# A change to a kernel

A Trainium2 kernel in raw Bass. Each change is traced through the code before it is run; then its result is given, and at the end why.

## The inputs

The reference program's inputs, by name, type and shape:

~~~text
x: float32 [64, 128, 128]
adj: float32 [128, 128]
L0_gnn_Wg0: float32 [128, 128]
L0_gnn_bg0: float32 [128]
L0_gnn_Wg1: float32 [128, 128]
L0_gnn_bg1: float32 [128]
L0_gnn_Wih: float32 [4, 512, 128]
L0_gnn_Whh: float32 [4, 512, 128]
L0_gnn_bih: float32 [4, 512]
L0_gnn_bhh: float32 [4, 512]
L1_gnn_W: float32 [128, 384]
~~~

## The kernel

This version passes the check below. Parts that the changes do not touch are left out, as marked.

~~~python
from contextlib import ExitStack
import concourse.bass as bass
from concourse import mybir
class Turn:
    def __init__(self, number, register=None, stride=0):
        self.number, self.register, self.stride = number, register, stride
    def times(self, per, plus=0):
        fixed = self.number * per + plus
        return fixed if self.register is None else self.register * (self.stride * per) + fixed
    def ring(self, size, later=0):
        return (self.number + later) % size
def turns(engine, first, loop_from, loop_to, last, unroll):
    for n in range(first, loop_from):
        yield Turn(n)
    with engine.Fori(0, (loop_to - loop_from + 1) // unroll) as i:
        for u in range(unroll):
            yield Turn(loop_from + u, i, unroll)
    for n in range(loop_to + 1, last + 1):
        yield Turn(n)
class Step:
    def __init__(self, p, k, stream, start, done, forgets):
        self.p, self.k, self.stream, self.start, self.done, self.forgets = p, k, stream, start, done, forgets
        self.first, self.last = k == 0, k == p - 1
def gnn_lstm_attention(nc, x, adj, Wg0, bg0, Wg1, bg1, Wih, Whh, bih, bhh, Wqkv, out):
    F32, F32R = mybir.dt.float32, mybir.dt.float32r
    ALU, ACT, AX_X = mybir.AluOpType, mybir.ActivationFunctionType, mybir.AxisListType.X
    B, T, D = x.shape
    SKIPS = Wih.shape[0]
    HEADS, HD = 4, D // 4
    EPS = 1e-5
    MASKED = -3e38
    GB = 4
    GC = GB * T
    NG = B // GB
    BANK = 512
    GATE_I, GATE_F, GATE_G, GATE_O = range(4)
    FIRST_STEP = (GATE_I, GATE_G, GATE_O)
    LATER_STEP = (GATE_F, GATE_I, GATE_G, GATE_O)
    VW = 64
    TILE_GRAPHS = {1: 4, 2: 8, 3: 8, 4: 16}
    WINDOWS = {p: T // p for p in TILE_GRAPHS}
    COLS = {p: TILE_GRAPHS[p] * WINDOWS[p] for p in TILE_GRAPHS}
    PAIRS = {p: B // (2 * TILE_GRAPHS[p]) for p in TILE_GRAPHS}
# ... lines 44 to 48 left out
    ALL_STEPS = total
    PAIR_GROUPS = 2 * TILE_GRAPHS[SKIPS] // GB
    WEIGHT_LOADS = 7
    SPARE = 4
    def seen(n):
        return n + SPARE
    ctx = ExitStack()
    with ctx:
        def sb(name, shape, dt=F32):
            return ctx.enter_context(nc.sbuf_tensor(name, shape, dt))
        def sem(name):
            return ctx.enter_context(nc.semaphore(name))
        counters = []
        def counter(name):
            counters.append(sem(name))
            return counters[-1]
        bank = ctx.enter_context(nc.psum_tensor("bank", [128, 8, BANK], F32))
# ... lines 66 to 72 left out
        state_lo = sb("state_lo", [D, 2, BANK], F32R)
        ident = sb("ident", [128, 128])
# ... lines 75 to 77 left out
        w0 = sb("w0", [D, D])
# ... lines 79 to 90 left out
        def part(region, at, n):
            return region[:, at * BANK:(at + n) * BANK].rearrange("p (n c) -> p n c", c=BANK)
# ... lines 93 to 98 left out
        w_nat = early[:, 11 * BANK:18 * BANK]
        w_half = part(early, 18, 2)
# ... lines 101 to 127 left out
        AX, H0, U, H1 = range(4)
        GATES_AT = 4
        TRANSPOSES, K_AND_V, Q, SCORES, PROB_T, WEIGHED = 0, 1, 2, 3, 5, 6
        carrier = sem("carrier")
        adj_in = sem("adj_in")
        weights_in = sem("weights_in")
        lstm_in = sem("lstm_in")
        consts_made = sem("consts_made")
        setup_mm = sem("setup_mm")
        setup_out = sem("setup_out")
        mask_made = sem("mask_made")
        bsum_made = sem("bsum_made")
        wt_made = sem("wt_made")
        wt_half = counter("wt_half")
        wt_hi = sem("wt_hi")
        wt_lo = counter("wt_lo")
        x_in = [sem(f"x_in_{n}") for n in "01"]
        ax_made = counter("ax_made")
        ax_out = counter("ax_out")
        h0_made = counter("h0_made")
        h0_biased = counter("h0_biased")
# ... lines 149 to 153 left out
        h1_hi = counter("h1_hi")
        h1_lo = counter("h1_lo")
        gate_made = [counter(f"gate_made_{g}") for g in "ifgo"]
        gate_active = [counter(f"gate_active_{g}") for g in "ifgo"]
# ... lines 158 to 161 left out
        state_hi_made = counter("state_hi_made")
        state_lo_made = counter("state_lo_made")
# ... lines 164 to 182 left out
        scores_made = counter("scores_made")
        masked_made = counter("masked_made")
# ... lines 185 to 194 left out
        def graph_turns(engine):
            return turns(engine, 0, 4, NG - 1, NG + 3, 2)
        def attention_turns(engine):
            return turns(engine, 0, 2, NG - 3, NG + 1, 3)
        def exists(turn, back=0):
            return 0 <= turn.number - back < NG
        def slot_exists(g, b, back):
            return 0 <= g.number * GB + b - back < B
        def ring_back(g, b, back):
            n = g.number * GB + b - back
            return (n // GB) % 3, n % GB
        def seq_cols(seq, s):
            p = s.p
            tile = seq[:, bass.ds(s.start, TILE_GRAPHS[p] * T)]
            if p == 1:
                return tile
            if T % p == 0:
                return tile.rearrange("d (w p) -> d w p", p=p)[:, :, s.k]
            return tile.rearrange("d (b t) -> d b t", t=T)[:, :, s.k:s.k + p * (WINDOWS[p] - 1) + 1:p]
        def shaped(ap, p):
            ap = ap[:, 0:COLS[p]]
            return ap if T % p == 0 else ap.rearrange("d (b w) -> d b w", w=WINDOWS[p])
        def first_lstm_step(g):
            return Step(1, 0, g.ring(2), g.times(GC, -4 * GC), g.times(1, -3), None)
        def step_of(p, pair, k, stream):
            width = TILE_GRAPHS[p] * T
            return Step(p, k, stream, pair.times(2 * width, stream * width),
                        pair.times(2 * p, STEPS_BEFORE[p] + 2 * k + stream + 1),
                        pair.times(2 * (p - 1), FORGETS_BEFORE[p] + 2 * (k - 1) + stream + 1))
        def step_before(s, pair):
            if s.stream == 1:
                return step_of(s.p, pair, s.k, 0)
            if not s.first:
                return step_of(s.p, pair, s.k - 1, 1)
            if pair.number > 0:
                return step_of(s.p, Turn(pair.number - 1, pair.register, pair.stride), s.p - 1, 1)
            return step_of(s.p - 1, Turn(PAIRS[s.p - 1] - 1), s.p - 2, 1) if s.p > 2 else None
        def lstm_pairs(engine, p):
            yield Turn(0)
            with engine.Fori(0, PAIRS[p] - 1) as i:
                yield Turn(1, i, 1)
        def lstm_phase(engine, lstm_step, attention_slot):
            for p in range(2, SKIPS):
                for pair in lstm_pairs(engine, p):
                    for k in range(p):
                        for stream in (0, 1):
                            lstm_step(step_of(p, pair, k, stream), pair)
            for pair in (Turn(0), Turn(1)):
                for k in range(SKIPS):
                    for stream in (0, 1):
                        lstm_step(step_of(SKIPS, pair, k, stream), pair)
                        if pair.number == 1:
                            slot = 2 * k + stream
                            attention_slot(Turn(slot // GB - 2), slot % GB)
        def transfers(turn, later=0):
            return turn.times(8, 8 * later + 16 - 8 * turn.ring(2, later))
        WT = [("ih", p) for p in range(SKIPS)] + [("hh", p) for p in range(1, SKIPS)]
        def lstm_weights(kind, p):
            return (wih_hi[:, p], wih_lo[:, p]) if kind == "ih" else (whh_hi[:, p - 1], whh_lo[:, p - 1])
        def alone(engine):
            engine.sem_inc(carrier, 1)
        def by_head(ap):
            return ap.rearrange("p (h c) -> p h c", h=HEADS)
        def by_graph(ap):
            return ap.rearrange("p (b c) -> p b c", b=GB)
        def of(n, width=T):
            return slice(n * width, (n + 1) * width)
        block = ctx.enter_context(nc.Block())
        @block.sync
        def _(sp):
            sp.dma_start(adj_nat[:], adj).then_inc(adj_in, 16)
            def load_x(g):
                sp.wait_ge(ax_made, seen(g.times(1, -1)))
                sp.dma_start(by_graph(x_tile[:, g.ring(2)]),
                             x[bass.ds(g.times(GB), GB)].rearrange("b t d -> t b d")).then_inc(x_in[g.ring(2)], 16)
            sp.dma_start(by_graph(x_tile[:, 0]), x[0:GB].rearrange("b t d -> t b d")).then_inc(x_in[0], 16)
            sp.dma_start(b0_rows[:], bg0.rearrange("(o d) -> o d", o=1).broadcast_to([128, D])).then_inc(weights_in, 16)
            sp.dma_start(w0[:], Wg0).then_inc(weights_in, 16)
            sp.dma_start(w1[:], Wg1).then_inc(weights_in, 16)
            sp.dma_start(b1_rows[:], bg1.rearrange("(o d) -> o d", o=1).broadcast_to([128, D])).then_inc(weights_in, 16)
            sp.dma_start(b_in[:, 0], bih.rearrange("p (g k) -> (p g) k", g=4)).then_inc(weights_in, 16)
            sp.dma_start(b_in[:, 1], bhh.rearrange("p (g k) -> (p g) k", g=4)).then_inc(weights_in, 16)
            sp.dma_start(wqkv[:], Wqkv).then_inc(weights_in, 16)
            for s in counters:
                sp.sem_inc(s, SPARE)
            load_x(Turn(1))
            sp.dma_start(w_nat[:, 0:4 * BANK].rearrange("k (n d) -> k n d", d=D),
                         Wih.rearrange("p (g k) d -> k (p g) d", g=4)).then_inc(lstm_in, 16)
            sp.dma_start(w_nat[:, 4 * BANK:7 * BANK].rearrange("k (n d) -> k n d", d=D),
                         Whh[1:SKIPS].rearrange("p (g k) d -> k (p g) d", g=4)).then_inc(lstm_in, 16)
            for g in turns(sp, 2, 2, NG - 1, NG - 1, 2):
                load_x(g)
            sp.wait_ge(h1_lo, seen(NG))
            for g in turns(sp, -2, 2, NG - 3, NG + 1, 3):
                if exists(g, -2):
                    sp.wait_ge(resid_made, seen(g.times(1, 2)))
                    sp.dma_start(by_graph(x_res), x[bass.ds(g.times(GB, 2 * GB), GB)].rearrange("b t d -> t b d")).then_inc(res_in, 16)
                if exists(g, 2):
                    sp.wait_ge(out_made, seen(g.times(1, -1)))
                    sp.dma_start(out[bass.ds(g.times(GB, -2 * GB), GB)].rearrange("b t d -> t b d"),
                                 by_graph(out_tile)).then_inc(stored, 16)
            sp.wait_ge(stored, seen(16 * NG))
        @block.gpsimd
        def _(pool):
            nc.gpsimd.memset(ident[:], 1.0).then_inc(consts_made, 1)
            pool.wait_ge(consts_made, 1)
            nc.gpsimd.affine_select(out=ident[:], in_=ident[:], compare_op=ALU.is_equal, fill=0.0, base=0,
                                    pattern=[[-1, 128]], channel_multiplier=1).then_inc(consts_made, 1)
            nc.gpsimd.memset(eps[:], EPS)
            nc.gpsimd.memset(minus_half[:], -0.5)
            def lstm_step(s, pair=None):
                pool.wait_ge(state_hi_made, seen(s.done))
                alone(pool)
                hi, lo = (seq_cols(seq_hi, s), seq_cols(seq_lo, s)) if s.last else (
                    shaped(state_hi[:, s.stream], s.p), shaped(state_lo[:, s.stream], s.p))
                nc.gpsimd.tensor_tensor(lo, shaped(state[:, s.stream], s.p), hi.bitcast(F32),
                                        ALU.subtract).then_inc(state_lo_made, 1)
                if s.p == SKIPS and pair.number == 0:
                    share = 18 * BANK // (2 * SKIPS)
                    at = 10 * BANK + (2 * s.k + s.stream) * share
                    nc.gpsimd.memset(early[:, at:at + share], 0.0).then_inc(ones_made, 1)
                    if s.last and s.stream == 1:
                        pool.wait_ge(ones_made, 2 * SKIPS)
                        nc.gpsimd.memset(v_aug[:, :, :, :, HD:HD + 1], 1.0).then_inc(ones_made, 1)
            for g in graph_turns(pool):
                if exists(g, 3):
                    pool.wait_ge(h1_hi, seen(g.times(1, -2)))
                    alone(pool)
                    cols = bass.ds(g.times(GC, -3 * GC), GC)
                    nc.gpsimd.tensor_tensor(seq_lo[:, cols], h1[:, g.ring(2, -3)],
                                            seq_hi[:, cols].bitcast(F32), ALU.subtract).then_inc(h1_lo, 1)
                if g.number == 2:
                    for n, (kind, p) in enumerate(WT):
                        hi, lo = lstm_weights(kind, p)
                        pool.wait_ge(wt_hi, n + 1)
                        nc.gpsimd.tensor_tensor(lo, w_half[:, n % 2], hi.bitcast(F32), ALU.subtract).then_inc(wt_lo, 1)
                if exists(g, 4):
                    lstm_step(first_lstm_step(g))
            def inverse_deviation(norm, count):
                pool.wait_ge(mom_made[norm], seen(count))
                nc.gpsimd.tensor_tensor(var_eps[:, norm], moments[:, norm, :, 1], eps[:], ALU.add).then_inc(eps_made[norm], 1)
                pool.wait_ge(eps_made[norm], seen(count))
                nc.gpsimd.tensor_tensor(rstd[:, norm], var_eps[:, norm], minus_half[:], ALU.pow).then_inc(rstd_made[norm], 1)
            def normalize(norm, dst, src, made):
                for b in range(GB):
                    last = nc.gpsimd.tensor_scalar(dst[:, of(b)], src[:, of(b)], rstd[:, norm, b:b + 1],
                                                   shift[:, norm, b:b + 1], ALU.mult, ALU.add)
                last.then_inc(made, 1)
            def attention_slot(g, b):
                if b == 0 and exists(g, -2):
                    if g.number == -2:
                        pool.wait_ge(state_lo_made, seen(STEPS_BEFORE[SKIPS] + 2 * SKIPS))
                    elif g.number == PAIR_GROUPS - 2:
                        pool.wait_ge(state_lo_made, seen(ALL_STEPS))
                    pool.wait_ge(ht_made, seen(g.times(1, 2)))
                    alone(pool)
                    cols = bass.ds(g.times(GC, 2 * GC), GC)
                    nc.gpsimd.tensor_tensor(h_sum, seq_hi[:, cols].bitcast(F32),
                                            seq_lo[:, cols].bitcast(F32), ALU.add).then_inc(hsum_made, 1)
                if b == 1 and exists(g, 2):
                    inverse_deviation(1, g.times(1, -1))
                if b == 2 and exists(g, -2):
                    inverse_deviation(0, g.times(1, 3))
                if slot_exists(g, b, 4):
                    ring, slot = ring_back(g, b, 4)
                    pool.wait_ge(attended_made, seen(g.times(GB, b - 3)))
                    nc.gpsimd.tensor_tensor(y[:, ring, of(slot)], attended[:, b % 2],
                                            x1[:, ring, of(slot)], ALU.add).then_inc(y_made, 1)
                if b == 2 and exists(g, 2):
                    pool.wait_ge(shift_made[1], seen(g.times(1, -1)))
                    pool.wait_ge(stored, seen(g.times(16, -32)))
                    alone(pool)
                    normalize(1, out_tile, y[:, g.ring(3, -2)], out_made)
                if b == 3 and exists(g, -2):
                    pool.wait_ge(shift_made[0], seen(g.times(1, 3)))
                    pool.wait_ge(x1t_made, seen(g.times(1, 0)))
                    if g.number >= 1:
                        pool.wait_ge(y_made, seen(g.times(GB, 0)))
                    alone(pool)
                    normalize(0, x1[:, g.ring(3, 2)], resid, x1_made)
# ... lines 375 to 379 left out
        def _(act):
            def activate(s, gate):
                act.wait_ge(gate_made[gate], seen(s.forgets if gate == GATE_F else s.done))
                n = (s.p - 1) * 4 + gate
                nc.scalar.activation(gates[:, s.stream, gate, 0:COLS[s.p]], bank[:, GATES_AT + gate, 0:COLS[s.p]],
                                     ACT.Tanh, bias=gate_bias[:, n:n + 1],
                                     scale=1.0 if gate == GATE_G else 0.5).then_inc(gate_active[gate], 1)
            def tanh_of_cell(s):
                act.wait_ge(cell_made, seen(s.done))
                nc.scalar.activation(tanh_cell[:, s.stream, 0:COLS[s.p]], cell[:, s.stream, 0:COLS[s.p]],
                                     ACT.Tanh, scale=0.5).then_inc(tanh_made, 1)
            def activate_gates(s, before=None):
                if before and not s.first:
                    tanh_of_cell(before)
                act.wait_ge(state_made, seen(s.done - 2))
                for n, gate in enumerate(FIRST_STEP if s.first else LATER_STEP):
                    activate(s, gate)
                    if before and s.first and n == 0:
                        tanh_of_cell(before)
            for g in graph_turns(act):
                if exists(g):
                    act.wait_ge(ax_made, seen(g.times(1, 1)))
                    act.wait_ge(h0_made, seen(g.times(1, -1)))
                    nc.scalar.activation(ax_sb[:, g.ring(2)], bank[:, AX], ACT.Copy).then_inc(ax_out, 1)
                if exists(g, 1):
                    act.wait_ge(h0_biased, seen(g.times(1, 0)))
                    act.wait_ge(u_made, seen(g.times(1, -2)))
                    nc.scalar.activation(h0[:, g.ring(2, -1)], h0_pre[:, 0], ACT.Relu).then_inc(h0_out, 1)
                if exists(g, 3):
                    act.wait_ge(h1_made, seen(g.times(1, -2)))
                    act.wait_ge(h1_lo, seen(g.times(1, -4)))
                    nc.scalar.activation(h1[:, g.ring(2, -3)], bank[:, H1], ACT.Relu, scale=2.0).then_inc(h1_out, 1)
                if g.number == 2:
                    for n in range(len(WT)):
                        act.wait_ge(wt_made, n + 1)
                        act.wait_ge(wt_lo, seen(n - 1))
                        nc.scalar.activation(w_half[:, n % 2], bank[:, 4 + n % 2], ACT.Copy, scale=0.5).then_inc(wt_half, 1)
                    act.wait_ge(setup_out, 3)
                if exists(g, 4):
                    activate_gates(first_lstm_step(g))
                    tanh_of_cell(first_lstm_step(g))
            def attention_slot(g, b):
                if slot_exists(g, b, 1):
                    m = (b - 1) % 2
                    act.wait_ge(max_made, seen(g.times(GB, b)))
                    act.wait_ge(probt_made, seen(g.times(GB, b - 2)))
                    for h in range(HEADS):
                        last = nc.scalar.activation(by_head(prob[:, m])[:, h], by_head(masked[:, m])[:, h],
                                                    ACT.Exp, bias=neg_max[:, m, h:h + 1])
                    last.then_inc(prob_made, 1)
                if slot_exists(g, b, 2):
                    m = b % 2
                    act.wait_ge(probt_made, seen(g.times(GB, b - 1)))
                    act.wait_ge(weighed_made, seen(g.times(GB, b - 3)))
                    nc.scalar.activation(prob_t[:, m], bank[:, PROB_T], ACT.Copy).then_inc(probt_out, 1)
                if b == 0 and exists(g, -1):
                    act.wait_ge(x1t_made, seen(g.times(1, 2)))
                    act.wait_ge(v_made, seen(g.times(1, 1)))
                    nc.scalar.activation(x1_t, bank[:, TRANSPOSES], ACT.Copy).then_inc(x1t_out, 1)
                if b == 2 and exists(g, -1):
                    nxt = g.ring(3, 1)
                    act.wait_ge(k_made, seen(g.times(1, 2)))
                    if g.number >= 2:
                        act.wait_ge(scores_made, seen(g.times(GB, -4)))
                    act.wait_ge(ones_made, 2 * SKIPS + 1)
                    for h in range(HEADS):
                        rows = of(h, HD)
                        last = nc.scalar.activation(k_exp[rows, nxt, h], bank[rows, K_AND_V], ACT.Copy)
                    last.then_inc(k_spread, 1)
                    act.wait_ge(q_made, seen(g.times(1, 2)))
                    nc.scalar.activation(q_t[:, nxt], bank[:, Q], ACT.Copy, scale=HD ** -0.5).then_inc(q_out, 1)
            def lstm_step(s, pair):
                activate_gates(s, step_before(s, pair))
            lstm_phase(act, lstm_step, attention_slot)
            tanh_of_cell(step_of(SKIPS, Turn(1), SKIPS - 1, 1))
            for g in attention_turns(act):
                for b in range(GB):
                    attention_slot(g, b)
        @block.vector
        def _(dve):
            def rows_of(p_ap, n):
                return p_ap.rearrange("p (o c) -> p o c", o=1).broadcast_to([128, n, p_ap.shape[1]])
            dve.wait_ge(setup_mm, 1)
            nc.vector.tensor_copy(adj_t[:], bank[:, 4, 0:T]).then_inc(setup_out, 1)
            dve.wait_ge(adj_in, 16)
            nc.vector.tensor_scalar(mask[:], adj_nat[:], 0.0, MASKED, ALU.is_equal, ALU.mult).then_inc(mask_made, 1)
            dve.wait_ge(weights_in, 16 * WEIGHT_LOADS)
            nc.vector.tensor_tensor(b_sum[:], b_in[:, 0], b_in[:, 1], ALU.add).then_inc(bsum_made, 1)
            dve.wait_ge(setup_mm, 2)
            nc.vector.tensor_copy(b0_term[:], bank[:, 5, 0:T]).then_inc(setup_out, 1)
            dve.wait_ge(setup_mm, 3)
            by_gate = bank[:, 6, 0:SKIPS * 4].rearrange("u (p g) -> u p g", g=4)
            to_gate = gate_bias[:].rearrange("u (p g) -> u p g", g=4)
            nc.vector.tensor_scalar(to_gate[:, :, GATE_I:GATE_G], by_gate[:, :, GATE_I:GATE_G], 0.5, None, ALU.mult)
            nc.vector.tensor_copy(to_gate[:, :, GATE_G], by_gate[:, :, GATE_G])
            nc.vector.tensor_scalar(to_gate[:, :, GATE_O], by_gate[:, :, GATE_O], 0.5, None, ALU.mult).then_inc(setup_out, 1)
            dve.wait_ge(mask_made, 1)
            dve.wait_ge(setup_out, 2)
            def lstm_step(s, pair=None):
                stream, c = s.stream, COLS[s.p]
                new = cell[:, stream, 0:c] if s.first else added[:, stream, 0:c]
                if not s.first:
                    dve.wait_ge(gate_active[GATE_F], seen(s.forgets))
                    nc.vector.scalar_tensor_tensor(kept[:, stream, 0:c], gates[:, stream, GATE_F, 0:c], 1.0,
                                                   cell[:, stream, 0:c], ALU.add, ALU.mult)
                dve.wait_ge(gate_active[GATE_I], seen(s.done))
                dve.wait_ge(gate_active[GATE_G], seen(s.done))
                nc.vector.scalar_tensor_tensor(new, gates[:, stream, GATE_I, 0:c], 1.0, gates[:, stream, GATE_G, 0:c],
                                               ALU.add, ALU.mult).then_inc(cell_made if s.first else term_made, 1)
                if not s.first:
                    dve.wait_ge(term_made, seen(s.forgets))
                    nc.vector.scalar_tensor_tensor(cell[:, stream, 0:c], kept[:, stream, 0:c], 0.5,
                                                   added[:, stream, 0:c], ALU.mult, ALU.add).then_inc(cell_made, 1)
                dve.wait_ge(gate_active[GATE_O], seen(s.done))
                dve.wait_ge(tanh_made, seen(s.done))
                dve.wait_ge(state_lo_made, seen(s.done - 2))
                nc.vector.scalar_tensor_tensor(state[:, stream, 0:c], gates[:, stream, GATE_O, 0:c], 1.0,
                                               tanh_cell[:, stream, 0:c], ALU.add, ALU.mult).then_inc(state_made, 1)
                dve.wait_ge(state_made, seen(s.done))
                alone(dve)
                into = seq_cols(seq_hi, s) if s.last else shaped(state_hi[:, stream], s.p)
                nc.vector.tensor_copy(into, shaped(state[:, stream], s.p)).then_inc(state_hi_made, 1)
            for g in graph_turns(dve):
                if exists(g, 1):
                    dve.wait_ge(h0_made, seen(g.times(1, 0)))
                    dve.wait_ge(h0_out, seen(g.times(1, -1)))
                    nc.vector.tensor_tensor(by_graph(h0_pre[:, 0]), by_graph(bank[:, H0]), rows_of(b0_term[:], GB),
                                            ALU.add).then_inc(h0_biased, 1)
                if exists(g, 2):
                    dve.wait_ge(u_made, seen(g.times(1, -1)))
                    dve.wait_ge(h1_made, seen(g.times(1, -3)))
                    nc.vector.tensor_tensor(by_graph(u_sb[:, g.ring(2, -2)]), by_graph(bank[:, U]), rows_of(b1_rows[:], GB),
                                            ALU.add).then_inc(u_out, 1)
                if exists(g, 3):
                    dve.wait_ge(h1_out, seen(g.times(1, -2)))
                    alone(dve)
                    nc.vector.tensor_copy(seq_hi[:, bass.ds(g.times(GC, -3 * GC), GC)],
                                          h1[:, g.ring(2, -3)]).then_inc(h1_hi, 1)
                if g.number == 2:
                    for n, (kind, p) in enumerate(WT):
                        dve.wait_ge(wt_half, seen(n + 1))
                        nc.vector.tensor_copy(lstm_weights(kind, p)[0], w_half[:, n % 2]).then_inc(wt_hi, 1)
                if exists(g, 4):
                    lstm_step(first_lstm_step(g))
            def moments_of(norm, src, count):
                for b in range(GB):
                    last = nc.vector.bn_stats(stats[:, b], src[:, of(b)])
                last.then_inc(bn_made[norm], 1)
                dve.wait_ge(bn_made[norm], seen(count))
                alone(dve)
                for b in range(GB):
                    last = nc.vector.bn_aggr(moments[:, norm, b], stats[:, b])
                last.then_inc(mom_made[norm], 1)
            def shift_of(norm, count):
                dve.wait_ge(rstd_made[norm], seen(count))
                nc.vector.scalar_tensor_tensor(shift[:, norm], moments[:, norm, :, 0], -1.0, rstd[:, norm],
                                               ALU.mult, ALU.mult).then_inc(shift_made[norm], 1)
            def attention_slot(g, b):
                if b == 3 and exists(g, -2):
                    shift_of(0, g.times(1, 3))
                if slot_exists(g, b, 4):
                    m, done = b % 2, g.times(GB, b - 3)
                    dve.wait_ge(weighed_made, seen(done))
                    weighed = bank[:, WEIGHED + m, 0:HEADS * VW].rearrange("p (h w) -> p h w", h=HEADS)
                    nc.vector.reciprocal(rec[:, m], weighed[:, :, HD]).then_inc(rec_made, 1)
                    dve.wait_ge(rec_made, seen(done))
                    dve.wait_ge(y_made, seen(g.times(GB, b - 5)))
                    nc.vector.tensor_tensor(attended[:, m].rearrange("p (h w) -> p h w", h=HEADS),
                                            weighed[:, :, 0:HD],
                                            rec[:, m].rearrange("p (h o) -> p h o", o=1).broadcast_to([128, HEADS, HD]),
                                            ALU.mult).then_inc(attended_made, 1)
                if slot_exists(g, b, 0):
                    m = b % 2
                    dve.wait_ge(scores_made, seen(g.times(GB, b + 1)))
                    dve.wait_ge(prob_made, seen(g.times(GB, b - 1)))
                    nc.vector.tensor_tensor(by_head(masked[:, m]), by_head(bank[:, SCORES + m]),
                                            rows_of(mask[:], HEADS), ALU.add).then_inc(masked_made, 1)
                    dve.wait_ge(masked_made, seen(g.times(GB, b + 1)))
                    nc.vector.tensor_reduce(neg_max[:, m], by_head(masked[:, m]), AX_X, ALU.max,
                                            negate=True).then_inc(max_made, 1)
                if b == 0 and exists(g, 2):
                    dve.wait_ge(y_made, seen(g.times(GB, -GB)))
                    moments_of(1, y[:, g.ring(3, -2)], g.times(1, -1))
                if b == 1 and exists(g, -2):
                    dve.wait_ge(ht_made, seen(g.times(1, 3)))
                    dve.wait_ge(res_in, g.times(16, 48))
                    dve.wait_ge(x1_made, seen(g.times(1, 2)))
                    nc.vector.scalar_tensor_tensor(resid, bank[:, TRANSPOSES], 0.5, x_res,
                                                   ALU.mult, ALU.add).then_inc(resid_made, 1)
                    dve.wait_ge(resid_made, seen(g.times(1, 3)))
                    moments_of(0, resid, g.times(1, 3))
                if b == 2 and exists(g, 2):
                    shift_of(1, g.times(1, -1))
                if b == 0 and exists(g):
                    dve.wait_ge(v_made, seen(g.times(1, 1)))
                    dve.wait_ge(ones_made, 2 * SKIPS + 1)
                    if g.number >= 1:
                        dve.wait_ge(weighed_made, seen(g.times(GB, -8)))
                    nc.vector.tensor_copy(v_aug[:, g.ring(3), :, :, 0:HD].rearrange("p b h w -> p (b h) w"),
                                          bank[:, K_AND_V].rearrange("p (n w) -> p n w", w=HD)).then_inc(v_out, 1)
# ... lines 580 to 584 left out
        def _(pe):
            pe.wait_ge(consts_made, 2)
            pe.wait_ge(adj_in, 16)
            nc.tensor.transpose(bank[:, 4, 0:T], adj_nat[:], ident[:]).then_inc(setup_mm, 1)
            def per_graph(out_bank, stationary, moving, made):
                for b in range(GB):
                    last = nc.tensor.matmul(bank[:, out_bank, of(b)], stationary[:, of(b)], moving, start=True, stop=True)
                last.then_inc(made, 1)
            def product(dst, hi, lo, x_hi, x_lo, start, stop):
                nc.tensor.matmul(dst, hi, x_hi, start=start, stop=False)
                nc.tensor.matmul(dst, lo, x_hi, start=False, stop=False)
                return nc.tensor.matmul(dst, hi, x_lo, start=False, stop=stop)
            def lstm_step(s, pair=None):
                order = FIRST_STEP if s.first else LATER_STEP
                if s.first:
                    if s.p == 1:
                        pe.wait_ge(h1_lo, seen(s.done))
                    elif s.p == 2:
                        pe.wait_ge(state_lo_made, seen(pair.times(4, 2 * s.stream + 2)))
                    elif s.p == 3:
                        pe.wait_ge(state_lo_made, seen(pair.times(4, STEPS_BEFORE[2] + 3 + s.stream)))
                    else:
                        pe.wait_ge(state_lo_made, seen(pair.times(12, STEPS_BEFORE[3] + 6 + 6 * s.stream)))
                for gate in order:
                    pe.wait_ge(gate_active[gate], seen((s.forgets if gate == GATE_F else s.done) - 1))
                    last = product(shaped(bank[:, GATES_AT + gate], s.p), wih_hi[:, s.p - 1, of(gate, D)],
                                   wih_lo[:, s.p - 1, of(gate, D)], seq_cols(seq_hi, s), seq_cols(seq_lo, s),
                                   True, s.first)
                    if s.first:
                        last.then_inc(gate_made[gate], 1)
                if not s.first:
                    pe.wait_ge(state_lo_made, seen(s.done - 2))
                    for gate in order:
                        product(shaped(bank[:, GATES_AT + gate], s.p), whh_hi[:, s.p - 2, of(gate, D)],
                                whh_lo[:, s.p - 2, of(gate, D)], shaped(state_hi[:, s.stream], s.p),
                                shaped(state_lo[:, s.stream], s.p), False, True).then_inc(gate_made[gate], 1)
            for g in graph_turns(pe):
                if exists(g):
                    if g.number == 0:
                        pe.wait_ge(setup_out, 1)
                    pe.wait_ge(x_in[g.ring(2)], transfers(g))
                    pe.wait_ge(ax_out, seen(g.times(1, 0)))
                    per_graph(AX, x_tile[:, g.ring(2)], adj_t[:], ax_made)
                if g.number == 0:
                    pe.wait_ge(weights_in, 16 * WEIGHT_LOADS)
                    nc.tensor.matmul(bank[:, 5, 0:T], b0_rows[:], adj_t[:], start=True, stop=True).then_inc(setup_mm, 1)
                    pe.wait_ge(bsum_made, 1)
                    nc.tensor.transpose(bank[:, 6, 0:SKIPS * 4], b_sum[:], ident[0:SKIPS * 4, 0:SKIPS * 4]).then_inc(setup_mm, 1)
                if exists(g, 1):
                    pe.wait_ge(ax_out, seen(g.times(1, 0)))
                    pe.wait_ge(h0_biased, seen(g.times(1, -1)))
                    nc.tensor.matmul(bank[:, H0], w0[:], ax_sb[:, g.ring(2, -1)], start=True, stop=True).then_inc(h0_made, 1)
                if exists(g, 2):
                    pe.wait_ge(h0_out, seen(g.times(1, -1)))
                    pe.wait_ge(u_out, seen(g.times(1, -2)))
                    per_graph(U, h0[:, g.ring(2, -2)], w1[:], u_made)
                if exists(g, 3):
                    pe.wait_ge(u_out, seen(g.times(1, -2)))
                    pe.wait_ge(h1_out, seen(g.times(1, -3)))
                    per_graph(H1, u_sb[:, g.ring(2, -3)], adj_t[:], h1_made)
                if g.number == 2:
                    pe.wait_ge(lstm_in, 32)
                    pe.wait_ge(setup_out, 3)
                    for n in range(len(WT)):
                        if n >= 2:
                            pe.wait_ge(wt_half, seen(n - 1))
                        for gate in range(4):
                            last = nc.tensor.transpose(bank[:, 4 + n % 2, of(gate, D)],
                                                       w_nat[:, of(n * 4 + gate, D)], ident[:])
                        last.then_inc(wt_made, 1)
                if exists(g, 4):
                    if g.number == 4:
                        pe.wait_ge(wt_lo, seen(len(WT)))
                    lstm_step(first_lstm_step(g))
            def attention_slot(g, b):
                if slot_exists(g, b, 0):
                    m, now = b % 2, g.ring(3)
                    if b == 0:
                        pe.wait_ge(k_spread, seen(g.times(1, 1)))
                        pe.wait_ge(q_out, seen(g.times(1, 1)))
                    pe.wait_ge(masked_made, seen(g.times(GB, b - 1)))
                    nc.tensor.matmul(by_head(bank[:, SCORES + m]), q_t[:, now, of(b)],
                                     k_exp[:, now, :, of(b)], start=True, stop=True).then_inc(scores_made, 1)
                if slot_exists(g, b, 2):
                    m = b % 2
                    pe.wait_ge(prob_made, seen(g.times(GB, b - 1)))
                    pe.wait_ge(probt_out, seen(g.times(GB, b - 2)))
                    for h in range(HEADS):
                        last = nc.tensor.transpose(by_head(bank[:, PROB_T])[:, h], by_head(prob[:, m])[:, h], ident[:])
                    last.then_inc(probt_made, 1)
                if b == 0 and exists(g, -1):
                    pe.wait_ge(x1_made, seen(g.times(1, 2)))
                    pe.wait_ge(resid_made, seen(g.times(1, 2)))
                    for n in range(GB):
                        last = nc.tensor.transpose(bank[:, TRANSPOSES, of(n)], x1[:, g.ring(3, 1), of(n)], ident[:])
                    last.then_inc(x1t_made, 1)
                if b == 1 and exists(g, -2):
                    pe.wait_ge(hsum_made, seen(g.times(1, 3)))
                    pe.wait_ge(x1t_out, seen(g.times(1, 2)))
                    for n in range(GB):
                        last = nc.tensor.transpose(bank[:, TRANSPOSES, of(n)], h_sum[:, of(n)], ident[:])
                    last.then_inc(ht_made, 1)
                if slot_exists(g, b, 3):
                    ring, slot = ring_back(g, b, 3)
                    m = (b - 3) % 2
                    pe.wait_ge(probt_out, seen(g.times(GB, b - 2)))
                    if slot == 0:
                        pe.wait_ge(v_out, seen(g.times(1, 1)))
                    pe.wait_ge(attended_made, seen(g.times(GB, b - 4)))
                    for h in range(HEADS):
                        nc_last = nc.tensor.matmul(bank[:, WEIGHED + m, of(h, VW)], by_head(prob_t[:, m])[:, h],
                                                   v_aug[:, ring, slot, h], start=True, stop=True)
                    nc_last.then_inc(weighed_made, 1)
                if b == 1 and exists(g, -1):
                    pe.wait_ge(x1t_out, seen(g.times(1, 2)))
                    pe.wait_ge(v_out, seen(g.times(1, 1)))
                    nc.tensor.matmul(bank[:, K_AND_V], wqkv[:, of(1, D)], x1_t, start=True, stop=True).then_inc(k_made, 1)
                    pe.wait_ge(q_out, seen(g.times(1, 1)))
                    nc.tensor.matmul(bank[:, Q], wqkv[:, of(0, D)], x1_t, start=True, stop=True).then_inc(q_made, 1)
                if b == 3 and exists(g, -1):
                    pe.wait_ge(k_spread, seen(g.times(1, 2)))
                    per_graph(K_AND_V, x1_t, wqkv[:, of(2, D)], v_made)
# ... lines 707 to 710 left out
_INS = ["x", "adj", "L0_gnn_Wg0", "L0_gnn_bg0", "L0_gnn_Wg1", "L0_gnn_bg1", "L0_gnn_Wih", "L0_gnn_Whh",
        "L0_gnn_bih", "L0_gnn_bhh", "L1_gnn_W"]
def kernel(**inputs):
# ... lines 714 to 719 left out
    for name in _INS:
        a = _np.ascontiguousarray(inputs[name])
        arrays[f"in_{name}"] = a
        args.append(nc.dram_tensor(f"in_{name}", a.shape, _mybir.dt.from_np(a.dtype), kind="ExternalInput").ap())
    out = nc.dram_tensor("out_x", inputs["x"].shape, _mybir.dt.from_np(_np.dtype("float32")), kind="ExternalOutput").ap()
# ... lines 725 to 728 left out
~~~

## The check

Each version is built for the chip and then run in the instruction-level simulator with its race detector on. The run must end, and the outputs must be finite and agree with the reference within bounds. A version can fail by a data race, a semaphore race, a deadlock, NaN or inf, wrong values, a read of memory that it has not written, or a refusal by the build. The simulator fills memory that was never written with NaN and refuses most reads of bytes that still belong to an earlier tile. The race detector takes semaphore waits and drains, with what follows from them, as order. Queue order serves between TensorE's matmuls and transposes, except in the row-tile case below; on another engine it does not order a compute instruction's write after an earlier compute instruction's read, whatever the distance. It also counts as data races, when nothing orders them, two engines on one PSUM bank and 32-partition quadrant, reads included; two matmuls from different row tiles of one tiling mode into one bank and quadrant; and two Pool instructions in which different Q7 cores both read or both write the same 16 partitions, the cores being counted from each operand's start partition. A wait on an engine's compute instruction covers its earlier compute instructions. Most reads of SBUF or PSUM bytes last written under another tensor's name are refused, padding included.

## Change 1, to the kernel above

~~~diff
--- before.py
+++ after.py
@@ -233,6 +233,7 @@
             yield Turn(0)
             with engine.Fori(0, PAIRS[p] - 1) as i:
                 yield Turn(1, i, 1)
+        SLOTS_AFTER = {1: [0], 2: [1], 3: [2], 4: [3, 4], 5: [5], 6: [6, 7]}
         def lstm_phase(engine, lstm_step, attention_slot):
             for p in range(2, SKIPS):
                 for pair in lstm_pairs(engine, p):
@@ -243,12 +244,19 @@
                 for k in range(SKIPS):
                     for stream in (0, 1):
                         lstm_step(step_of(SKIPS, pair, k, stream), pair)
-                        if pair.number == 1:
-                            slot = 2 * k + stream
+                        for slot in SLOTS_AFTER.get(2 * k + stream, []) if pair.number == 1 else []:
                             attention_slot(Turn(slot // GB - 2), slot % GB)
         def transfers(turn, later=0):
             return turn.times(8, 8 * later + 16 - 8 * turn.ring(2, later))
-        WT = [("ih", p) for p in range(SKIPS)] + [("hh", p) for p in range(1, SKIPS)]
+        WT = [("ih", 0)] + [(kind, p) for p in range(1, SKIPS) for kind in ("ih", "hh")]
+        WT_TURN = {2: (None, 0), NG: (1, 2), NG + 1: (3, 4), NG + 2: (5, 6)}
+        WT_BANK = (4, AX, AX, AX, H0, AX, H0)
+        def weights_now(turn, late_in_turn):
+            n = WT_TURN.get(turn.number, (None, None))[late_in_turn]
+            return [] if n is None else [n]
+        def matrix_at(n):
+            kind, p = WT[n]
+            return 4 * (p if kind == "ih" else SKIPS + p - 1)
         def lstm_weights(kind, p):
             return (wih_hi[:, p], wih_lo[:, p]) if kind == "ih" else (whh_hi[:, p - 1], whh_lo[:, p - 1])
         def alone(engine):
@@ -268,8 +276,8 @@
                 sp.dma_start(by_graph(x_tile[:, g.ring(2)]),
                              x[bass.ds(g.times(GB), GB)].rearrange("b t d -> t b d")).then_inc(x_in[g.ring(2)], 16)
             sp.dma_start(by_graph(x_tile[:, 0]), x[0:GB].rearrange("b t d -> t b d")).then_inc(x_in[0], 16)
+            sp.dma_start(w0[:], Wg0).then_inc(weights_in, 16)
             sp.dma_start(b0_rows[:], bg0.rearrange("(o d) -> o d", o=1).broadcast_to([128, D])).then_inc(weights_in, 16)
-            sp.dma_start(w0[:], Wg0).then_inc(weights_in, 16)
             sp.dma_start(w1[:], Wg1).then_inc(weights_in, 16)
             sp.dma_start(b1_rows[:], bg1.rearrange("(o d) -> o d", o=1).broadcast_to([128, D])).then_inc(weights_in, 16)
             sp.dma_start(b_in[:, 0], bih.rearrange("p (g k) -> (p g) k", g=4)).then_inc(weights_in, 16)
@@ -316,18 +324,21 @@
                     if s.last and s.stream == 1:
                         pool.wait_ge(ones_made, 2 * SKIPS)
                         nc.gpsimd.memset(v_aug[:, :, :, :, HD:HD + 1], 1.0).then_inc(ones_made, 1)
+            def weights_lo(n):
+                hi, lo = lstm_weights(*WT[n])
+                pool.wait_ge(wt_hi, n + 1)
+                nc.gpsimd.tensor_tensor(lo, w_half[:, n % 2], hi.bitcast(F32), ALU.subtract).then_inc(wt_lo, 1)
             for g in graph_turns(pool):
+                for n in weights_now(g, 0):
+                    weights_lo(n)
                 if exists(g, 3):
                     pool.wait_ge(h1_hi, seen(g.times(1, -2)))
                     alone(pool)
                     cols = bass.ds(g.times(GC, -3 * GC), GC)
                     nc.gpsimd.tensor_tensor(seq_lo[:, cols], h1[:, g.ring(2, -3)],
                                             seq_hi[:, cols].bitcast(F32), ALU.subtract).then_inc(h1_lo, 1)
-                if g.number == 2:
-                    for n, (kind, p) in enumerate(WT):
-                        hi, lo = lstm_weights(kind, p)
-                        pool.wait_ge(wt_hi, n + 1)
-                        nc.gpsimd.tensor_tensor(lo, w_half[:, n % 2], hi.bitcast(F32), ALU.subtract).then_inc(wt_lo, 1)
+                for n in weights_now(g, 1):
+                    weights_lo(n)
                 if exists(g, 4):
                     lstm_step(first_lstm_step(g))
             def inverse_deviation(norm, count):
@@ -396,7 +407,13 @@
                     activate(s, gate)
                     if before and s.first and n == 0:
                         tanh_of_cell(before)
+            def halve_weights(n):
+                act.wait_ge(wt_made, n + 1)
+                act.wait_ge(wt_lo, seen(n - 1))
+                nc.scalar.activation(w_half[:, n % 2], bank[:, WT_BANK[n]], ACT.Copy, scale=0.5).then_inc(wt_half, 1)
             for g in graph_turns(act):
+                for n in weights_now(g, 0):
+                    halve_weights(n)
                 if exists(g):
                     act.wait_ge(ax_made, seen(g.times(1, 1)))
                     act.wait_ge(h0_made, seen(g.times(1, -1)))
@@ -409,11 +426,9 @@
                     act.wait_ge(h1_made, seen(g.times(1, -2)))
                     act.wait_ge(h1_lo, seen(g.times(1, -4)))
                     nc.scalar.activation(h1[:, g.ring(2, -3)], bank[:, H1], ACT.Relu, scale=2.0).then_inc(h1_out, 1)
+                for n in weights_now(g, 1):
+                    halve_weights(n)
                 if g.number == 2:
-                    for n in range(len(WT)):
-                        act.wait_ge(wt_made, n + 1)
-                        act.wait_ge(wt_lo, seen(n - 1))
-                        nc.scalar.activation(w_half[:, n % 2], bank[:, 4 + n % 2], ACT.Copy, scale=0.5).then_inc(wt_half, 1)
                     act.wait_ge(setup_out, 3)
                 if exists(g, 4):
                     activate_gates(first_lstm_step(g))
@@ -449,9 +464,13 @@
                     act.wait_ge(q_made, seen(g.times(1, 2)))
                     nc.scalar.activation(q_t[:, nxt], bank[:, Q], ACT.Copy, scale=HD ** -0.5).then_inc(q_out, 1)
             def lstm_step(s, pair):
-                activate_gates(s, step_before(s, pair))
+                if s.p < SKIPS or pair.number == 0 or s.first and s.stream == 0:
+                    activate_gates(s, step_before(s, pair))
+                else:
+                    activate_gates(s)
+                if s.p == SKIPS and pair.number == 1:
+                    tanh_of_cell(s)
             lstm_phase(act, lstm_step, attention_slot)
-            tanh_of_cell(step_of(SKIPS, Turn(1), SKIPS - 1, 1))
             for g in attention_turns(act):
                 for b in range(GB):
                     attention_slot(g, b)
@@ -499,7 +518,12 @@
                 alone(dve)
                 into = seq_cols(seq_hi, s) if s.last else shaped(state_hi[:, stream], s.p)
                 nc.vector.tensor_copy(into, shaped(state[:, stream], s.p)).then_inc(state_hi_made, 1)
+            def weights_hi(n):
+                dve.wait_ge(wt_half, seen(n + 1))
+                nc.vector.tensor_copy(lstm_weights(*WT[n])[0], w_half[:, n % 2]).then_inc(wt_hi, 1)
             for g in graph_turns(dve):
+                for n in weights_now(g, 0):
+                    weights_hi(n)
                 if exists(g, 1):
                     dve.wait_ge(h0_made, seen(g.times(1, 0)))
                     dve.wait_ge(h0_out, seen(g.times(1, -1)))
@@ -515,10 +539,8 @@
                     alone(dve)
                     nc.vector.tensor_copy(seq_hi[:, bass.ds(g.times(GC, -3 * GC), GC)],
                                           h1[:, g.ring(2, -3)]).then_inc(h1_hi, 1)
-                if g.number == 2:
-                    for n, (kind, p) in enumerate(WT):
-                        dve.wait_ge(wt_half, seen(n + 1))
-                        nc.vector.tensor_copy(lstm_weights(kind, p)[0], w_half[:, n % 2]).then_inc(wt_hi, 1)
+                for n in weights_now(g, 1):
+                    weights_hi(n)
                 if exists(g, 4):
                     lstm_step(first_lstm_step(g))
             def moments_of(norm, src, count):
@@ -590,16 +612,21 @@
                 for b in range(GB):
                     last = nc.tensor.matmul(bank[:, out_bank, of(b)], stationary[:, of(b)], moving, start=True, stop=True)
                 last.then_inc(made, 1)
-            def product(dst, hi, lo, x_hi, x_lo, start, stop):
+            def product(dst, hi, lo, x_hi, x_lo, start, stop, x_lo_made=None):
                 nc.tensor.matmul(dst, hi, x_hi, start=start, stop=False)
                 nc.tensor.matmul(dst, lo, x_hi, start=False, stop=False)
+                if x_lo_made:
+                    pe.wait_ge(*x_lo_made)
                 return nc.tensor.matmul(dst, hi, x_lo, start=False, stop=stop)
             def lstm_step(s, pair=None):
                 order = FIRST_STEP if s.first else LATER_STEP
+                lo_made = None
                 if s.first:
                     if s.p == 1:
-                        pe.wait_ge(h1_lo, seen(s.done))
+                        pe.wait_ge(h1_hi, seen(s.done))
+                        lo_made = h1_lo, seen(s.done)
                     elif s.p == 2:
+                        pe.wait_ge(wt_lo, seen(len(WT)))
                         pe.wait_ge(state_lo_made, seen(pair.times(4, 2 * s.stream + 2)))
                     elif s.p == 3:
                         pe.wait_ge(state_lo_made, seen(pair.times(4, STEPS_BEFORE[2] + 3 + s.stream)))
@@ -609,16 +636,34 @@
                     pe.wait_ge(gate_active[gate], seen((s.forgets if gate == GATE_F else s.done) - 1))
                     last = product(shaped(bank[:, GATES_AT + gate], s.p), wih_hi[:, s.p - 1, of(gate, D)],
                                    wih_lo[:, s.p - 1, of(gate, D)], seq_cols(seq_hi, s), seq_cols(seq_lo, s),
-                                   True, s.first)
+                                   True, s.first, lo_made if gate == order[0] else None)
                     if s.first:
                         last.then_inc(gate_made[gate], 1)
                 if not s.first:
-                    pe.wait_ge(state_lo_made, seen(s.done - 2))
+                    pe.wait_ge(state_hi_made, seen(s.done - 2))
+                    lo_made = state_lo_made, seen(s.done - 2)
                     for gate in order:
                         product(shaped(bank[:, GATES_AT + gate], s.p), whh_hi[:, s.p - 2, of(gate, D)],
                                 whh_lo[:, s.p - 2, of(gate, D)], shaped(state_hi[:, s.stream], s.p),
-                                shaped(state_lo[:, s.stream], s.p), False, True).then_inc(gate_made[gate], 1)
+                                shaped(state_lo[:, s.stream], s.p), False, True,
+                                lo_made if gate == order[0] else None).then_inc(gate_made[gate], 1)
+            def transpose_weights(n):
+                pe.wait_ge(lstm_in, 32)
+                if n == 0:
+                    pe.wait_ge(setup_out, 1)
+                elif WT_BANK[n] in WT_BANK[:n]:
+                    pe.wait_ge(wt_half, seen(max(m for m in range(n) if WT_BANK[m] == WT_BANK[n]) + 1))
+                elif WT_BANK[n] == AX:
+                    pe.wait_ge(ax_out, seen(NG))
+                else:
+                    pe.wait_ge(h0_biased, seen(NG))
+                for gate in range(4):
+                    last = nc.tensor.transpose(bank[:, WT_BANK[n], of(gate, D)],
+                                               w_nat[:, of(matrix_at(n) + gate, D)], ident[:])
+                last.then_inc(wt_made, 1)
             for g in graph_turns(pe):
+                for n in weights_now(g, 0):
+                    transpose_weights(n)
                 if exists(g):
                     if g.number == 0:
                         pe.wait_ge(setup_out, 1)
@@ -642,19 +687,12 @@
                     pe.wait_ge(u_out, seen(g.times(1, -2)))
                     pe.wait_ge(h1_out, seen(g.times(1, -3)))
                     per_graph(H1, u_sb[:, g.ring(2, -3)], adj_t[:], h1_made)
-                if g.number == 2:
-                    pe.wait_ge(lstm_in, 32)
-                    pe.wait_ge(setup_out, 3)
-                    for n in range(len(WT)):
-                        if n >= 2:
-                            pe.wait_ge(wt_half, seen(n - 1))
-                        for gate in range(4):
-                            last = nc.tensor.transpose(bank[:, 4 + n % 2, of(gate, D)],
-                                                       w_nat[:, of(n * 4 + gate, D)], ident[:])
-                        last.then_inc(wt_made, 1)
+                for n in weights_now(g, 1):
+                    transpose_weights(n)
                 if exists(g, 4):
                     if g.number == 4:
-                        pe.wait_ge(wt_lo, seen(len(WT)))
+                        pe.wait_ge(wt_lo, seen(1))
+                        pe.wait_ge(setup_out, 3)
                     lstm_step(first_lstm_step(g))
             def attention_slot(g, b):
                 if slot_exists(g, b, 0):
~~~

### Trace

1. Hunks in order.
   - `SLOTS_AFTER` and `lstm_phase`: places attention slots 0 to 7 differently among the eight steps of the last LSTM pair, on every engine that uses it.
   - `WT`, `WT_TURN`, `WT_BANK`, `matrix_at`: new order, turns and PSUM banks (4, 0, 0, 0, 1, 0, 1) for the seven weight matrices.
   - sync: `w0` and `b0_rows` loads swapped.
   - Pool, ACT, DVE: the weight blocks become `weights_lo`, `halve_weights`, `weights_hi`, on `w_half`, `wt_half`, `wt_hi`, `wt_lo`.
   - ACT `lstm_step`: for the last pair, `tanh_of_cell` follows its own step; the trailing call goes.
   - PE: `product` takes a late wait for the low part; `h1_hi` and `state_hi_made` are waited on first; `wt_lo` 7 moves to p = 2; `transpose_weights` is added; turn 4 waits for `wt_lo` 1 and `setup_out` 3.

2. Sizes. `lstm_phase` gives p = 4 two pairs, so B = 64, NG = 16 and PAIR_GROUPS = 8. Loop turns carry numbers 4 and 5 only, so keys 2, 16, 17 and 18 of `WT_TURN` match static turns, once each. n = 0 runs late in turn 2, then (1,2), (3,4), (5,6).

3. Are matrices paired with the right columns? `WT` is ih0, ih1, hh1, ih2, hh2, ih3, hh3. `matrix_at` gives 0, 4, 16, 8, 20, 12, 24. The load puts Wih in units 0 to 15 and Whh[1:] in 16 to 27, so each index matches.

4. Weight banks on PE. n = 0 uses bank 4 after `setup_out` 1, the copy of `adj_t`. n = 1 uses bank 0 after `ax_out` seen(16), the last ACT read of AX; `exists(g)` is false at turn 16. n = 2, 3 and 5 wait for `wt_half` seen(2), seen(3) and seen(4), the last reads of bank 0. n = 4 uses bank 1 after `h0_biased` seen(16); n = 6 waits for `wt_half` seen(5). At turn 4, `wt_lo` 1 covers the ACT read of bank 4, and `setup_out` 3 covers banks 5 and 6.

5. `w_half` reuse: ACT at n waits for `wt_lo` seen(n-1), so Pool has finished matrix n-2, and Pool followed `wt_hi`, so DVE has too. n = 6 waits for five completions. The slot is free each time.

6. Can the new turns block? At turn 16 PE needs ACT's `ax_out` of turn 15, which precedes the gates there. ACT's `halve_weights(1)` needs only that transpose, and DVE and Pool follow in the same sequence. Late n = 2 needs `wt_half` 2, already issued ahead. Turns 17 and 18 repeat this with counts 3 to 7. No cycle appears.

7. `w_nat` and `w_half` now live until turn 18. The buffer offsets at lines 93 to 127 are partly left out. Units 10 to 27 of `early` are zeroed during p = 4 while LSTM work runs. Pool reaches that through `state_hi_made`, after PE's `wt_lo` 7 at p = 2, so even Pool's own reads of `w_half` precede it.

8. Low-part waits. For p = 1, the first gate's third matmul waits for `h1_lo`; later gates follow it on PE. Later steps wait for `state_hi_made` at done-2 and then `state_lo_made` before the first `state_lo` read. Each read has its producer.

9. ACT tanh in the last pair. Step 0 still takes `before` from pair 0's last step, then its own tanh. Steps 1 to 7 use `activate_gates(s)` and then their own tanh. `tanh_made` stays in step order and the last step is included.

10. Slot placement. Old: slot n after step n. New: 0 after 1, 1 after 2, 2 after 3, 3 and 4 after 4, 5 after 5, 6 and 7 after 6. Order is identical on all engines, so the engines stay aligned. Slot 7, however, now precedes step 7. Does any order rest on slot 7 following step 7?

11. Attention banks: SCORES + m is 3 or 4, PROB_T is 5, WEIGHED is 6 or 7, while gates use 4 to 7. The first attention write into a gate bank is PE at turn 0, b = 1: `bank[:, SCORES + m]` with m = 1, bank 4, all 128 partitions. Bank 4 is also GATE_I, read by ACT in step 7 through `bank[:, GATES_AT + gate, 0:COLS[s.p]]`.

12. What orders that ACT read before the PE write? PE at turn 0, b = 0 waits for `k_spread` seen(1), `q_out` seen(1), `masked_made` seen(-1), `x1_made` seen(2) and `resid_made` seen(2). At b = 1, before the matmul, it waits only for `masked_made` seen(0), that is 4, which the SPARE increment already supplies.
    - `k_spread` 1 and `q_out` 1 are ACT's slot 6 (g = -1, b = 2), which follows step 6 and precedes step 7.
    - `resid_made` 2 is DVE's slot 5, also before step 7.
    - `x1_made` 2 is Pool's slot 7 (g = -1, b = 3).

13. Formerly Pool ran step 7 before slot 7. It waited on `state_hi_made` of step 7, which follows DVE's waits for `gate_active`, including GATE_I. So `x1_made` 2 carried ACT's gate reads to PE. Now Pool's slot 7 follows only step 6. Its waits are `shift_made[0]` seen(2), DVE's slot 7 and likewise ahead of DVE step 7, and `x1t_made` seen(-1). Neither reaches step 7.

14. Could PE's own step 7 supply the order? Its waits on `gate_active` are for done-1, step 6; afterwards it only increments `gate_made`. Nothing PE meets before the b = 1 scores matmul depends on step 7's `gate_active`. `hsum_made` and `x1t_out` at b = 1 come after that matmul in program order. PE lines 707 to 710 are left out; the printed lines hold no such wait.

15. Consequence. The scores matmul can overwrite bank 4 while ACT still reads GATE_I of step 7, in the same quadrants. The Trainium skill's PSUM page says a TensorE write and a ScalarE read of one bank and quadrant at once collide and the hardware does not arbitrate. The detector counts the unordered pair whatever the simulated timing. Later writes to banks 5 to 7 wait through `prob_made`, whose ACT work follows step 7.

16. Weighing. The weight rescheduling, low-part waits and tanh order close. The moved slot 7 drops the only printed chain from step 7's gate reads to PE's first write of bank 4. The forecast is a data race on PSUM bank 4, between ACT's GATE_I activation of the last LSTM step and PE's second scores matmul.

Verdict before the run: it fails with a data race (chance of passing: 8 in 100).

### Result

The version failed with a data race.

~~~text
PsumBankConflict: PSUM bank conflict (core 0): Activation READ(bank) and the earlier PE WRITE(bank) both use PSUM bank 4, partitions 0-31, and nothing orders them: the earlier instruction is PE instruction #1451 and engine Activation is only synchronized with PE instructions through #1439.
Prior Instruction I-4515 :  PE Matmult wait:S[masked_made]>=4 out=[dt.float32@bank_set+2048:[[4096, 128], [1, 512]]] in=[dt.float32@early_set+8320:[[14336, 128], [512, 4], [1, 128]], dt.float32@early_set+3712:[[14336, 128], [1, 128]]] start_tensor_calc=True stop_tensor_calc=True tile_size=(128, 128) tile_position=(0, 0)  update:S[scores_made]++1
Current Instruction I-1446 : ACT Activation wait:S[gate_made_i]>=76 out=[dt.float32@late_set+2048:[[9216, 128], [1, 512]]] in=[dt.float32@bank_set+2048:[[4096, 128], [1, 512]], dt.float32@gate_bias_set+12:[[16, 128], [1, 1]], 0.5, 0] func=ActivationFunctionType.Tanh  update:S[gate_active_i]++1
~~~

## Trying a fix

Steps 12 and 13 found it: PE #1451 is the matmul with `masked_made` >= 4; ACT I-1446, `gate_made_i` >= 76, is step 72's GATE_I. PE must wait for that step. `state_lo_made` at ALL_STEPS carries its ACT, DVE and Pool work and keeps slot 7 early.

~~~diff
--- before.py
+++ after.py
@@ -701,4 +701,6 @@
                         pe.wait_ge(k_spread, seen(g.times(1, 1)))
                         pe.wait_ge(q_out, seen(g.times(1, 1)))
+                        if g.number == 0:
+                            pe.wait_ge(state_lo_made, seen(ALL_STEPS))
                     pe.wait_ge(masked_made, seen(g.times(GB, b - 1)))
                     nc.tensor.matmul(by_head(bank[:, SCORES + m]), q_t[:, now, of(b)],
~~~

Pool's last `state_lo_made` follows DVE's `state_hi_made` 72, which follows every gate activation of that step, so both first scores matmuls come after the reads. Turn 0 is static, so the wait is issued once. PE has issued step 7 by then and Pool's slot 7 needs nothing from turn 0, so no cycle should form. The remaining risk is a second race, in the moved weights or in buffers whose lines are left out. Chance of passing: 84 in 100.

The patched version passed the check.

The patched version passes in the simulator, though it was not run on a chip. The wait cures the fault and keeps slot 7 ahead of step 7. It adds more order than bank 4 needs: it also holds the b = 0 matmul on bank 3 and waits for Pool's subtraction, giving up that overlap. Moving slot 7 after step 7 in `SLOTS_AFTER` is another place to mend; that version was not run.

## Why change 1 failed

The rule is in the Trainium skill's PSUM page and in the check: two engines on one bank and quadrant need an order. Before the change Pool's slot 7 followed its step 7, so `x1_made` reached back through `state_hi_made` and DVE's `gate_active` waits to ACT's reads. A run on a chip could be harmed (not run): the accesses may collide, or scores may replace the preactivations before ACT reads them.

The trace in hindsight. The forecast was right. Steps 10 to 13, with the conclusion of step 14, decided it, and the message names the pair that step 16 forecast; its count also fits the 72 steps that B = 64 in step 2 implies.

Step 14's "afterwards it only increments `gate_made`" is inexact: PE's step 7 also waits for `state_hi_made` and `state_lo_made` at done-2, but those belong to step 5 and do not reach the last gate reads. Step 7 of the trace leaned on buffer offsets partly left out, and step 14 noted left-out PE lines; the message settles the latter, since nothing ordered the pair.

The patched version keeps the weight rescheduling, the late low-part waits and the tanh order of steps 3 to 9, and it passes with them together. That settles those doubts for the check, although no run tested one of those hunks alone.

To carry over. When a change moves a slot of work ahead of another phase's last step, check for each PSUM bank and quadrant the two phases share whether the first access of the new phase, read or write, still waits on something that follows the last access of the old phase by another engine, since a transitive wait may have depended on the old order.
